# A change to a kernel

A Trainium2 kernel in Tile for eight cores. Each change is traced through the code before it is run; then its result is given, and at the end why.

## The inputs

From the reference program:

~~~python
kernel_name = 'mk_decoder_postln_d1_seqx_r4_b5c017'
~~~

The reference program's inputs, by name, type and shape, before any split over the cores:

~~~text
x: bfloat16 [16, 256, 512]
ctx_512: bfloat16 [16, 256, 128]
L0_attn_Wq: bfloat16 [512, 512]
L0_attn_bq: bfloat16 [512]
L0_attn_Wk: bfloat16 [512, 512]
L0_attn_bk: bfloat16 [512]
L0_attn_Wv: bfloat16 [512, 512]
L0_attn_bv: bfloat16 [512]
L0_attn_Wo: bfloat16 [512, 512]
L0_attn_bo: bfloat16 [512]
L0_ffn_w_gate: bfloat16 [2048, 512]
L0_ffn_w_up: bfloat16 [2048, 512]
L0_ffn_w_down: bfloat16 [512, 2048]
~~~

## The kernel

This version passes the check below.

~~~python
import numpy as np
import concourse.bass as bass
import concourse.tile as tile
from concourse import mybir
ALL = ("core_a", "core_b", "hbm")
F32 = mybir.dt.float32
BF = mybir.dt.bfloat16
F16 = mybir.dt.float16
ALU = mybir.AluOpType
ACT = mybir.ActivationFunctionType
AX = mybir.AxisListType
def input_shard_spec():
    return {
        "x": (ALL, None, None),
        "ctx_512": (ALL, None, None),
        "L0_ffn_w_gate": (ALL, None),
        "L0_ffn_w_up": (ALL, None),
        "L0_ffn_w_down": (None, ALL),
    }
def _hadamard(n):
    h = np.array([[1.0]], np.float32)
    while h.shape[0] < n:
        h = np.block([[h, h], [h, -h]])
    return h
def kernel(tc, ins, outs):
    nc = tc.nc
    groups = [list(range(8))]
    from concourse.libnrt import PhysicalAddress, get_dma_mask_from_physical, logical_to_physical_core_id
    def route(logical, node):
        me = logical_to_physical_core_id(logical, node & 1, trn_type="TRN2")
        p0 = logical_to_physical_core_id(logical - logical % 8, node & 1, trn_type="TRN2")
        return me, p0, get_dma_mask_from_physical(me, p0)
    incs = sum(bin(route(r, 0)[2]).count("1") for r in range(1, 8))
    x, ctx = ins["x"], ins["ctx_512"]
    wg, wu, wd = ins["L0_ffn_w_gate"], ins["L0_ffn_w_up"], ins["L0_ffn_w_down"]
    out = outs[0]
    h128 = _hadamard(128)
    h4 = _hadamard(4)
    hr = np.zeros((128, 4, 512), np.float32)
    for a in range(4):
        for m in range(4):
            hr[:, a, m * 128:(m + 1) * 128] = h4[a, m] * h128
    import ml_dtypes
    bfc = np.concatenate([np.eye(128, dtype=np.float32), hr.reshape(128, -1)], axis=1)
    bfc = bfc.astype(ml_dtypes.bfloat16)
    c_bf = nc.inline_tensor(bfc, name="c_bf")
    c_f16 = nc.inline_tensor(np.eye(128, dtype=np.float16), name="c_f16")
    from contextlib import ExitStack
    EPE, EACT, EDVE, EPOOL, ESP = (mybir.EngineType.PE, mybir.EngineType.Activation, mybir.EngineType.DVE,
                                   mybir.EngineType.Pool, mybir.EngineType.SP)
    es = ExitStack()
    cst = es.enter_context(tc.sbuf_pool(name="cst", bufs=1))
    ps = es.enter_context(tc.psum_pool(name="ps", bufs=1))
    slots = {}
    class Hd:
        def __init__(self, pool=None, make=None, t=None):
            self.pool, self.make, self.t = pool, make, t
            self.writers, self.users = [], []
            self.slot = None
    ops = []
    class Op:
        pass
    def op(eng, cost, fn, w=(), r=(), bonus=0.0, urgent=False, bank=None):
        o = Op()
        o.bank = bank
        o.urgent = urgent
        o.eng = eng if isinstance(eng, tuple) else (eng,)
        o.cost, o.fn, o.bonus, o.i = cost, fn, bonus, len(ops)
        o.deps = set()
        for h in r:
            o.deps.update(h.writers)
        o.new = [h for h in w if h.pool is not None and not h.users]
        for h in w:
            if h.pool is not None and h.writers:
                o.deps.add(h.writers[0])
            h.writers.append(o)
        o.uses = {*w, *r}
        for h in o.uses:
            h.users.append(o)
        o.succ = []
        for d in o.deps:
            d.succ.append(o)
        ops.append(o)
        return o
    LAT = 0.13
    LA, LP = 0.0, 12.0
    def run():
        seq, seen = [], set()
        def visit(o):
            if o not in seen:
                seen.add(o)
                for n in o.succ:
                    visit(n)
                seq.append(o)
        for o in ops:
            visit(o)
        for o in seq:
            o.cp = o.cost + max((s.cp + LAT for s in o.succ), default=0.0)
        for o in ops:
            o.prio = o.cp + o.bonus
            o.left = len(o.deps)
            o.ready = 0.0
        left = {}
        for o in ops:
            for h in o.uses:
                left[h] = left.get(h, 0) + 1
        free = {p: [(0.0, k) for k in range(n)] for p, n in slots.items()}
        engt = {}
        bank = {"w": 0.0, "r": 0.0}
        avail = [o for o in ops if o.left == 0]
        order = []
        while avail:
            best, cand = None, {}
            hold = {h.pool for o in avail if o.urgent and o.ready <= max(engt.values()) for h in o.new}
            for o in avail:
                if o.urgent:
                    if all(len(free[p]) >= sum(h.pool == p for h in o.new) for p in free) and o.ready <= max(engt.values()):
                        best = (None, o, o.ready)
                        break
                    continue
                t = max([o.ready] + [engt.get(e, 0.0) for e in o.eng])
                if o.bank:
                    t = max(t, bank["wr"[o.bank == "w"]])
                if any(h.pool in hold for h in o.new):
                    continue
                need = {}
                ok = True
                for h in o.new:
                    k = need.get(h.pool, 0)
                    fl = sorted(free[h.pool])
                    if k >= len(fl):
                        ok = False
                        break
                    t = max(t, fl[k][0])
                    need[h.pool] = k + 1
                if ok:
                    cand.setdefault(o.eng[0], []).append((t, o))
            if best is None and cand:
                pick = []
                for e, c in cand.items():
                    tm = min(t for t, _ in c) + 0.2
                    p1 = max((o.prio, -t, -o.i, o, t) for t, o in c if t <= tm)
                    c2 = [(o.prio, -t, -o.i, o, t) for t, o in c if t < p1[4] + min(p1[3].cost, LA) and o.prio > p1[0] + LP]
                    pick.append(max(c2) if c2 else p1)
                best = min(((t, -p, -i, o, t) for p, _, i, o, t in pick))[2:]
            if best is None:
                for o in avail:
                    if o.urgent and all(len(free[p]) >= sum(h.pool == p for h in o.new) for p in free):
                        best = (None, o, o.ready)
            assert best is not None, "no slot"
            _, o, t = best
            avail.remove(o)
            for h in o.new:
                free[h.pool].sort()
                _, h.slot = free[h.pool].pop(0)
            end = t + o.cost
            for e in o.eng:
                engt[e] = engt.get(e, 0.0) + o.cost if o.urgent else end
            o.t0 = t
            if o.bank:
                bank[o.bank] = max(bank[o.bank], end + 0.16)
            order.append(o)
            for h in o.uses:
                left[h] -= 1
                if left[h] == 0 and h.pool is not None:
                    free[h.pool].append((max(u.t0 + u.cost for u in h.users) + LAT, h.slot))
            for s in o.succ:
                s.left -= 1
                s.ready = max(s.ready, end + (0.0 if s.eng == o.eng == ("PE",) else 0.06 if s.eng == o.eng else 0.16 if o.eng == ("PE",) else LAT))
                if s.left == 0:
                    avail.append(s)
        place()
        for o in order:
            for h in o.new:
                h.t = h.make(h.slot)
            o.fn()
        return max(o.t0 + o.cost for o in ops)
    def psum(kind, dt=F32, shape=(128, 512)):
        return Hd(kind, lambda k: ps.tile(list(shape), dt, tag=f"{kind}{k}", name=f"{kind}{k}"))
    slots["mm"] = 7
    slots["pv"] = 3
    slots["dp"] = 1
    pvt = []
    def third(k):
        if not pvt:
            pvt.append(ps.tile([128, 3, 8, 17], F32, tag="pv0", name="pv0"))
        return pvt[0][:, k]
    dyn = es.enter_context(tc.sbuf_pool(name="dyn", bufs=1))
    placed = []
    def nbytes(shape, dt):
        n = int(np.prod(shape[1:])) * (4 if dt == F32 else 2)
        return (n + 31) // 32 * 32
    def sb(tag, n, shape, dt=BF):
        slots[tag] = n
        h = Hd(tag, None)
        h.shape, h.dt, h.nm = list(shape), dt, f"{tag}_{len(placed)}"
        h.off = None
        placed.append(h)
        return h
    top = [0]
    def early(shape, dt, name):
        h = sb(name, 1, shape, dt)
        h.pool = None
        h.off = top[0]
        top[0] += nbytes(shape, dt)
        h.t = dyn.tile(h.shape, dt, name=name, offset=h.off)
        return h
    def place():
        done = []
        for h in placed:
            h.a = -1.0 if h.off is not None else min(u.t0 for u in h.users)
            h.z = max(u.t0 + u.cost for u in h.users) + 0.3
        for h in sorted(placed, key=lambda h: h.a):
            if h.off is None:
                n = nbytes(h.shape, h.dt)
                off = 0
                for q in sorted((q for q in done if q.z > h.a), key=lambda q: q.off):
                    if q.off - off >= n:
                        break
                    off = max(off, q.off + nbytes(q.shape, q.dt))
                h.off = off
                h.make = lambda k, h=h: dyn.tile(h.shape, h.dt, name=h.nm, offset=h.off)
            done.append(h)
    def keep(shape, dt, name, pool=cst):
        return Hd(t=pool.tile(list(shape), dt, name=name))
    uid = [0]
    def small(shape=(128, 2), dt=F32):
        uid[0] += 1
        return keep(shape, dt, f"sm{uid[0]}")
    def d(n, mode=1.0, o=0.07):
        return n * 1.04e-3 / mode + o
    def a(n, o=0.07):
        return n * 0.833e-3 + o
    erl = cst
    xT = [early([128, 4, 256], BF, f"xT{i}") for i in range(2)]
    wT = {nm: early([128, 4, 512], BF, "t" + nm) for nm in ("Wq", "Wk", "Wv", "Wo")}
    ctxT = cst.tile([128, 512], BF, name="ctxT")
    raw = early([128, 3072], BF, "raw")
    bias = cst.tile([128, 4], BF, name="bias")
    brow = cst.tile([128, 2, 512], BF, name="brow")
    ident = keep([128, 128], BF, "ident")
    bof = cst.tile([128, 512], BF, name="bof")
    xnh = early([128, 4, 512], BF, "xn")
    xn = xnh.t
    ctn = cst.tile([128, 2, 2, 128], BF, name="ctn")
    kex = keep([128, 4, 8, 512], BF, "kex")
    hrt = keep([128, 4, 512], BF, "hrt")
    idf16 = keep([128, 128], F16, "idf16")
    kscr = nc.dram_tensor("kscr", [4, 2, 16, 512], BF)
    rv_ = raw.t
    sy = nc.sync
    with tc.manual_schedule(engines={EPOOL, ESP, EACT, EDVE}):
        sy.dma_start_transpose(xT[0].t[:], x[0, :, :])
        sy.dma_start_transpose(wT["Wk"].t[:], ins["L0_attn_Wk"][:, :])
        sy.dma_start_transpose(wT["Wv"].t[:], ins["L0_attn_Wv"][:, :])
        sy.dma_start_transpose(wT["Wq"].t[:], ins["L0_attn_Wq"][:, :])
        sy.dma_start_transpose(ctxT[:], ctx[:, :, :].rearrange("b t c -> (b t) c"))
        sy.dma_start(out=xn[:, 0:2, :], in_=x[0, :, :].rearrange("(s p) d -> p s d", p=128))
        sy.dma_start_transpose(xT[1].t[:], x[1, :, :])
        sy.dma_start_transpose(wT["Wo"].t[:], ins["L0_attn_Wo"][:, :])
        tbl = cst.tile([1, 2], F32, name="tbl")
        nc.vector.memset(tbl[:], 0.0)
        nc.scalar.activation(tbl[:, 1:2], tbl[:, 0:1], ACT.Exp)
        kz = kex.t[:].rearrange("p a b c -> p (a b c)").bitcast(mybir.dt.uint32)
        onesb = keep([128, 512], BF, "onesb")
        U32 = mybir.dt.uint32
        bz = brow[:].rearrange("p a f -> p (a f)").bitcast(U32)
        nc.vector.memset(onesb.t[:].bitcast(U32), 0x3F803F80)
        nc.vector.memset(bz, 0)
        nc.vector.memset(bz[32:64, :], 0x3D003D00)
        nc.vector.memset(kz[:, 0:2880], 0)
        kzf = kex.t[:].rearrange("p a b c -> p (a b c)").bitcast(F32)
        zero = cst.tile([128, 1], F32, name="zero")
        g = nc.gpsimd
        g.memset(zero[:], 0.0)
        nc.scalar.activation(kzf[:, 2880:5120], zero[:].to_broadcast([128, 2240]), ACT.Copy)
        for i, nm in enumerate(("bq", "bk")):
            g.dma_start(out=brow[0:1, i, :], in_=ins["L0_attn_" + nm][:].unsqueeze(0))
        g.dma_start(out=bias[:], in_=ins["L0_attn_bv"][:].rearrange("(t p) -> p t", p=128))
        g.dma_start(out=bof[:], in_=ins["L0_attn_bo"][:].unsqueeze(0).to_broadcast([128, 512]))
        g.memset(kz[:, 5120:8192], 0)
        vaug = keep([128, 2, 2, 8, 17], BF, "vaug")
        g.memset(vaug.t[:], 1.0)
        g.dma_start(out=kscr[:, :, :, :].rearrange("f j d t -> (f j d) t"), in_=ctxT[:])
        g.dma_start(out=ident.t[:], in_=c_bf[:, 0:128])
        sy.dma_start(out=ctn[:], in_=ctx[:, :, :].rearrange("b (t p) c -> p b t c", p=128))
        for j in range(4, 8):
            sy.dma_start(out=kex.t[16 * j:16 * j + 16, :, j, :], in_=kscr[:, j // 4, :, :].rearrange("f d t -> d f t"))
        sy.dma_start_transpose(rv_[:, 0:1024].rearrange("p (k i) -> p k i", k=4), wg[:, :])
        sy.dma_start_transpose(rv_[:, 1024:2048].rearrange("p (k i) -> p k i", k=4), wu[:, :])
        sy.dma_start_transpose(rv_[:, 2048:3072].rearrange("p (k i) -> p k i", k=2), wd[:, :])
        sy.dma_start(out=xn[:, 2:4, :], in_=x[1, :, :].rearrange("(s p) d -> p s d", p=128))
        sy.dma_start(out=hrt.t[:].rearrange("p a f -> p (a f)"), in_=c_bf[:, 128:])
        sy.dma_start(out=idf16.t[:], in_=c_f16[:])
    def ext(t, *hs):
        op("X%d" % len(ops), t, lambda: None, w=hs)
    op("ACT", 5.0, lambda: None, bonus=500)
    op("POOL", 9.5, lambda: None, bonus=500)
    ext(4.0, xT[0])
    ext(5.3, wT["Wk"])
    ext(7.5, wT["Wv"])
    ext(9.6, wT["Wq"])
    ext(15.0, wT["Wo"])
    ext(12.6, xT[1])
    ext(19.3, raw)
    kscrh = Hd()
    ext(12.5, kscrh)
    ext(25.0, hrt, idf16)
    ext(5.5, ident)
    vec, act, pe, gp = nc.vector, nc.scalar, nc.tensor, nc.gpsimd
    biasf = keep([128, 4], F32, "biasf")
    neg1 = keep([128, 1], F32, "neg1")
    nhalf = keep([128, 4], F32, "nhalf")
    ones = keep([128, 128], F32, "ones")
    def consts():
        vec.memset(nhalf.t[:], -0.5)
        vec.memset(neg1.t[:], -1.0)
        vec.memset(ones.t[:], 1.0)
    op("DVE", 4.7, consts, w=[nhalf, neg1, ones], bonus=500)
    def biases():
        vec.tensor_copy(biasf.t[:], bias[:])
    bh = Hd(t=bias)
    ext(4.5, bh)
    op("DVE", 0.1, biases, w=[biasf], r=[bh], bonus=500)
    ctnh = Hd(t=ctn)
    xnb = [Hd(), Hd()]
    ext(12.0, xnb[0])
    ext(16.5, ctnh)
    ext(23.0, xnb[1])
    xb = [sb("xb", 2, [128, 2, 512], F32) for b in range(2)]
    for b in range(2):
        for q in range(2):
            op("POOL", 1.1, lambda b=b, q=q: gp.tensor_tensor(xb[b].t[:, q, :], xn[:, 2 * b + q, :], bof[:], op=ALU.add), w=[xb[b]], r=[xnb[b], xnh], bonus=500 if b == 0 else 0)
        if b == 0:
            op("POOL", 0.6, lambda: gp.tensor_copy(vaug.t[:, :, :, :, 0:16].rearrange("p b t k d -> p (b t) k d"), ctn[:].rearrange("p b t (k d) -> p (b t) k d", d=16)), w=[vaug], r=[ctnh], bonus=20)
    def kexdma():
        for j in range(4):
            gp.dma_start(out=kex.t[16 * j:16 * j + 16, :, j, :], in_=kscr[:, j // 4, :, :].rearrange("f d t -> d f t"))
    kd = Hd()
    op("POOL", 2.2, kexdma, w=[kd], r=[kscrh], bonus=490)
    op("XK", 2.0, lambda: None, w=[kex], r=[kd])
    ksq = sb("ksq", 1, [128, 512], F32)
    op("ACT", 0.55, lambda: act.activation(ksq.t[:], ctn[:].rearrange("p b t c -> p (b t c)"), ACT.Square), w=[ksq], r=[ctnh], bonus=-40)
    kn = keep([128, 33], F32, "kn")
    def guard1():
        vec.tensor_reduce(out=kn.t[:, 0:32], in_=ksq.t[:].rearrange("p (g d) -> p g d", d=16), axis=AX.X, op=ALU.add)
        vec.tensor_reduce(out=kn.t[:, 32:33], in_=kn.t[:, 0:32], axis=AX.X, op=ALU.max)
        vec.tensor_scalar(kn.t[:, 32:33], kn.t[:, 32:33], 190.0, None, op0=ALU.is_gt)
    op("DVE", 0.95, guard1, w=[kn], r=[ksq], bonus=45)
    gps = psum("mm")
    op("PE", 0.1, lambda: pe.matmul(gps.t[0:1, 0:1], lhsT=ones.t[:, 0:1], rhs=kn.t[:, 32:33], start=True, stop=True), w=[gps], r=[kn, ones], bonus=62)
    gi = keep([1, 1], mybir.dt.int32, "gi")
    op("DVE", 0.1, lambda: vec.tensor_copy(gi.t[:], gps.t[0:1, 0:1]), w=[gi], r=[gps], bonus=62)
    flag = keep([1, 1], F32, "flagh")
    fl = []
    def loadflag():
        fl.append(nc.values_load(gi.t[0:1, 0:1], min_val=0, max_val=128))
    op(("PE", "ACT", "DVE", "POOL"), 0.15, loadflag, w=[flag], r=[gi], urgent=True)
    def layernorm(ys, outs_, tgt, bonus=0.0):
        for i, (yh, yv) in enumerate(ys):
            mv, st, rs_ = small((128, 2)), small((128, 6)), small((128, 1))
            op("DVE", 0.61, lambda st=st, yv=yv: vec.bn_stats(st.t[:], yv()), w=[st], r=[yh], bonus=bonus)
            def agg(st=st, mv=mv):
                vec.bn_aggr(mv.t[:], st.t[:])
                vec.tensor_scalar(mv.t[:, 1:2], mv.t[:, 1:2], 1e-5, None, op0=ALU.add)
            op("DVE", 0.22, agg, w=[mv], r=[st], bonus=bonus)
            op("POOL", 0.66, lambda mv=mv, rs_=rs_: gp.tensor_tensor(rs_.t[:], mv.t[:, 1:2], nhalf.t[:, 0:1], op=ALU.pow), w=[rs_], r=[mv, nhalf], bonus=bonus)
            op("DVE", 0.46, lambda i=i, yv=yv, mv=mv, rs_=rs_: vec.tensor_scalar(outs_[i](), yv(), mv.t[:, 0:1], rs_.t[:, 0:1], op0=ALU.subtract, op1=ALU.mult), w=[tgt[i]], r=[yh, rs_, mv], bonus=bonus)
    x1 = [keep([128, 2, 512], BF, f"x1_{b}") for b in range(2)]
    x1h = [[Hd(), Hd()] for b in range(2)]
    x1T = [keep([128, 4, 256], BF, f"x1T{b}") for b in range(2)]
    x1Th = [[Hd(), Hd()] for b in range(2)]
    y2 = [keep([128, 512], F32, f"y2_{u}") for u in range(4)]
    B_LIN, B_ATT, B_PRE, B_GATE, B_TAIL = (70.0, 35.0), (40.0, 30.0, 20.0, 10.0), (35.0, 33.0, 28.0, 25.0), (10.0, 8.0, 4.0, 2.0), (9.0, 6.0, 3.0, 0.0)
    def transposes(sh, src, dh, dst, evac, bonus):
        tp = psum("mm", BF, (128, 4, 128))
        def tr():
            for k in range(4):
                pe.transpose(tp.t[:, k, :], src(k), ident.t[:])
        op("PE", 0.27, tr, w=[tp], r=[sh, ident], bonus=bonus)
        if evac == "ACT":
            op("ACT", a(512), lambda: act.copy(dst(), tp.t[:]), w=[dh], r=[tp], bonus=bonus)
        else:
            op("DVE", d(512, 2), lambda: vec.tensor_copy(dst(), tp.t[:]), w=[dh], r=[tp], bonus=bonus)
    def warm():
        wp = ps.tile([128, 512], F32, tag="mm6", name="mm6")
        for _ in range(9):
            pe.matmul(wp[:], lhsT=onesb.t[:, 0:128], rhs=onesb.t[:], start=True, stop=True)
    op("PE", 3.9, warm, r=[onesb], bonus=500)
    def linattn(b):
        bo_ = B_LIN[b]
        cT = sb("cT", 2, [128, 4, 256])
        def proj(nm, ft):
            pp = psum("mm", F32, (128, 256))
            def f():
                for k in range(4):
                    pe.matmul(pp.t[:], lhsT=wT[nm].t[:, k, ft * 128:(ft + 1) * 128], rhs=xT[b].t[:, k, :], start=(k == 0), stop=(k == 3 and nm == "Wv"))
                if nm != "Wv":
                    pe.matmul(pp.t[:], lhsT=brow[:, int(nm == "Wk"), ft * 128:(ft + 1) * 128], rhs=onesb.t[:, 0:256], start=False, stop=True)
            op("PE", (0.54 if nm == "Wv" else 0.66), f, w=[pp], r=[wT[nm], xT[b], bh, onesb], bonus=bo_)
            return pp
        for ft in range(4):
            ph = {}
            for i, nm in ((1, "Wk"), (0, "Wq")):
                pp = proj(nm, ft)
                e = sb("e", 3, [128, 256])
                op("ACT", 0.36, lambda e=e, pp=pp: act.activation(e.t[:], pp.t[:], ACT.Exp, bias=neg1.t[:, 0:1]), w=[e], r=[pp, neg1], bonus=bo_)
                p_ = ph[nm] = sb("ph" + nm, 8, [128, 256])
                op("DVE", 0.34, lambda p_=p_, pp=pp, e=e: vec.scalar_tensor_tensor(p_.t[:], e.t[:], 1.0, pp.t[:], op0=ALU.min, op1=ALU.max), w=[p_], r=[pp, e], bonus=bo_)
            pv = proj("Wv", ft)
            kv = sb("kv", 4, [128, 256])
            if b == 0:
                va = sb("va", 2, [128, 256])
                op("ACT", 0.36, lambda va=va, pv=pv, ft=ft: act.activation(va.t[:], pv.t[:], ACT.Identity, bias=biasf.t[:, ft:ft + 1]), w=[va], r=[pv, biasf], bonus=bo_)
                op("DVE", 0.2, lambda kv=kv, va=va, k_=ph["Wk"]: vec.tensor_tensor(kv.t[:], va.t[:], k_.t[:], op=ALU.mult), w=[kv], r=[va, ph["Wk"]], bonus=bo_)
            else:
              op("DVE", 0.40, lambda kv=kv, pv=pv, k_=ph["Wk"], ft=ft: vec.scalar_tensor_tensor(kv.t[:], pv.t[:], biasf.t[:, ft:ft + 1], k_.t[:], op0=ALU.add, op1=ALU.mult), w=[kv], r=[pv, ph["Wk"], biasf], bonus=bo_)
            cu = sb("cu", 4, [128, 256])
            op("DVE", 0.58, lambda kv=kv, cu=cu: vec.tensor_tensor_scan(cu.t[:], onesb.t[:, 0:256], kv.t[:], 0.0, op0=ALU.mult, op1=ALU.add), w=[cu], r=[kv, onesb], bonus=bo_)
            op("DVE", 0.20, lambda cu=cu, q_=ph["Wq"], ft=ft: vec.tensor_tensor(cT.t[:, ft, :], q_.t[:], cu.t[:], op=ALU.mult), w=[cT], r=[cu, ph["Wq"]], bonus=bo_)
        ys = []
        for s in range(2):
            o_ = psum("mm")
            def wo(s=s, o_=o_):
                for k in range(4):
                    pe.matmul(o_.t[:], lhsT=cT.t[:, k, s * 128:(s + 1) * 128], rhs=wT["Wo"].t[:, k, :], start=(k == 0), stop=(k == 3))
            op("PE", 1.055, wo, w=[o_], r=[cT, wT["Wo"]], bonus=bo_)
            y = sb("y", 3, [128, 512], F32)
            op("DVE", 0.61, lambda y=y, o_=o_, s=s: vec.scalar_tensor_tensor(y.t[:], o_.t[:], 32.0 ** -0.5, xb[b].t[:, s, :], op0=ALU.mult, op1=ALU.add), w=[y], r=[o_, xb[b]], bonus=bo_)
            ys.append((y, lambda y=y: y.t[:]))
        layernorm(ys, [lambda s=s: x1[b].t[:, s, :] for s in range(2)], x1h[b], bo_)
        for s in range(2):
            transposes(x1h[b][s], lambda k, s=s: x1[b].t[:, s, k * 128:(k + 1) * 128], x1Th[b][s], lambda s=s: x1T[b].t[:, :, s * 128:(s + 1) * 128], "DVE", bo_)
    exps = []
    chain, chain2, attn = Hd(), Hd(), Hd()
    G = {nm: keep(sh, dt, nm) for nm, sh, dt in (("gP", [128, 2, 256], BF), ("gT", [128, 2, 2, 128], BF), ("gqf", [128, 128], BF), ("gkf", [128, 8, 256], BF), ("gm", [128, 2], F32), ("gat", [128, 2, 16], F32))}
    PVB = 10
    def attention(u):
        b, s = u // 2, u % 2
        bo_ = B_ATT[u]
        ts = slice(s * 128, (s + 1) * 128)
        for ft in range(4):
            po = Hd("pv", third)
            for pr in range(2):
                kvh = 2 * ft + pr
                ex = [sb("ex", 12, [128, 4, 128]) for _ in range(2)]
                for tt in range(2):
                    sc = psum("mm", F32, (128, 4, 128))
                    def scf(sc=sc, tt=tt, ft=ft, pr=pr):
                        for h in range(4):
                            pe.matmul(sc.t[:, h, :], lhsT=kex.t[:, ft, 4 * pr + h, b * 256 + tt * 128:b * 256 + tt * 128 + 128],
                                      rhs=x1T[b].t[:, ft, ts], start=True, stop=True)
                    op("PE", 0.265, scf, w=[sc, chain], r=[kex, x1Th[b][s], chain], bonus=bo_ + 3)
                    exps.append(op("ACT", a(512), lambda e=ex[tt], sc=sc: act.activation(e.t[:], sc.t[:], ACT.Exp, scale=0.25), w=[ex[tt]], r=[sc], bonus=bo_))
                def pv(ex=ex, po=po, kvh=kvh, pr=pr):
                    for h in range(4):
                        for tt in range(2):
                            pe.matmul(po.t[:, 4 * pr + h, :], lhsT=ex[tt].t[:, h, :], rhs=vaug.t[:, b, tt, kvh, :], start=(tt == 0), stop=(tt == 1))
                op("PE", 0.19, pv, w=[po, chain2], r=[*ex, vaug, chain2], bonus=bo_ + PVB, bank="w")
            fs = slice(ft * 128, ft * 128 + 128)
            rc = small((128, 8))
            op("DVE", 0.13, lambda po=po, rc=rc: vec.reciprocal(rc.t[:], po.t[:, :, 16]), w=[rc], r=[po], bonus=bo_ + PVB, bank="r")
            at = sb("at", 3, [128, 8, 16], F32)
            op("DVE", 0.21, lambda po=po, rc=rc, at=at: vec.tensor_tensor(at.t[:], po.t[:, :, 0:16], rc.t[:].unsqueeze(2).to_broadcast([128, 8, 16]), op=ALU.mult), w=[at], r=[rc, po], bonus=bo_ + PVB, bank="r")
            op("DVE", 0.21, lambda at=at, fs=fs: vec.tensor_tensor(y2[u].t[:, fs], at.t[:].rearrange("p h d -> p (h d)"), x1[b].t[:, s, fs], op=ALU.add), w=[y2[u], attn], r=[at, x1h[b][s]], bonus=bo_ + PVB)
        gs, gt, gq = psum("mm", F32, (128, 2, 256)), psum("mm", BF, (128, 2, 2, 128)), psum("mm", F32, (128, 2, 17))
        gP, gT, gqf, gkf, gm, gat = (G[k] for k in ("gP", "gT", "gqf", "gkf", "gm", "gat"))
        def fallback():
            with tc.If(fl[0] > 0):
                with tc.For_i(0, 4, 1) as ft:
                    vec.tensor_copy(gqf.t[:], x1T[b].t[:, bass.ds(ft, 1), ts].rearrange("p a f -> p (a f)"))
                    vec.tensor_copy(gkf.t[:], kex.t[:, bass.ds(ft, 1), :, b * 256:b * 256 + 256].rearrange("p a v f -> p (a v) f"))
                    for r in range(4):
                        for v in range(2):
                            pe.matmul(gs.t[:, v, :], lhsT=gqf.t[:], rhs=gkf.t[:, 2 * r + v, :], start=True, stop=True)
                        vec.tensor_reduce(out=gm.t[:], in_=gs.t[:], axis=AX.X, op=ALU.max)
                        vec.tensor_scalar(gm.t[:], gm.t[:], -0.25, None, op0=ALU.mult)
                        for v in range(2):
                            act.activation(gP.t[:, v, :], gs.t[:, v, :], ACT.Exp, scale=0.25, bias=gm.t[:, v:v + 1])
                        for v in range(2):
                            for tt in range(2):
                                pe.transpose(gt.t[:, v, tt, :], gP.t[:, v, tt * 128:(tt + 1) * 128], ident.t[:])
                        vec.tensor_copy(gT.t[:], gt.t[:])
                        for v in range(2):
                            for tt in range(2):
                                pe.matmul(gq.t[:, v, :], lhsT=gT.t[:, v, tt, :], rhs=vaug.t[:, b, tt, bass.ds(2 * ft + r // 2, 1), :], start=(tt == 0), stop=(tt == 1))
                        vec.reciprocal(gm.t[:], gq.t[:, :, 16])
                        vec.tensor_tensor(gat.t[:], gq.t[:, :, 0:16], gm.t[:].unsqueeze(2).to_broadcast([128, 2, 16]), op=ALU.mult)
                        c0 = ft * 128 + r * 32
                        vec.tensor_tensor(y2[u].t[:, bass.ds(c0, 32)], gat.t[:].rearrange("p h d -> p (h d)"), x1[b].t[:, s, bass.ds(c0, 32)], op=ALU.add)
        op(("PE", "ACT", "DVE", "POOL"), 0.2, fallback, w=[y2[u], gs, gt, gq], r=[flag, y2[u], kex, vaug, x1Th[b][s], x1h[b][s], ident], bonus=bo_, urgent=True)
    mine = keep([128, 3072], BF, "mine")
    wall = [keep([128, 8, 2048], BF, "wallA"), keep([128, 8, 1024], BF, "wallB")]
    ws = keep([128, 4], F32, "ws")
    wsh = keep([128, 2], F32, "wsh")
    def weights():
        B_ = 60.0
        wsum = keep([128, 3], F32, "wsum")
        for i in range(3):
            op("ACT", a(1024) + 0.1, lambda i=i: act.activation(mine.t[:, i * 1024:(i + 1) * 1024], raw.t[:, i * 1024:(i + 1) * 1024], ACT.Abs, accum_out=wsum.t[:, i:i + 1]), w=[wsum, mine], r=[raw], bonus=B_)
        sps = psum("mm")
        op("PE", 0.1, lambda: pe.matmul(sps.t[0:2, 0:3], lhsT=ones.t[:, 0:2], rhs=wsum.t[:], start=True, stop=True), w=[sps], r=[wsum, ones], bonus=B_)
        smine = keep([2, 4], F32, "smine")
        def cp():
            vec.memset(smine.t[:], 0.0)
            vec.tensor_copy(smine.t[:, 0:3], sps.t[0:2, 0:3])
        op("DVE", 0.2, cp, w=[smine], r=[sps], bonus=B_)
        sall = keep([2, 8, 4], F32, "sall")
        def bc0():
            with tc.collective(replica_groups=groups, shared_outs=[sall.t[:]], sems=1) as cc:
                (rs,) = cc.sems
                cc.remote_dma_broadcast_einops(sall.t[:], smine.t[:], remote_sem=rs, repeat="R p f -> S p R f")
                cc.wait_inc(rs, 16, acquire=[sall.t[:]])
        s_ = Hd()
        op("POOL", 0.5, bc0, w=[s_], r=[smine], bonus=B_)
        op("XS", 4.0, lambda: None, w=[sall], r=[s_], bonus=B_)
        bps = psum("mm")
        op("PE", 0.1, lambda: pe.matmul(bps.t[:, 0:32], lhsT=ones.t[0:1, :], rhs=sall.t[0:1, :, :].rearrange("p r f -> p (r f)"), start=True, stop=True), w=[bps], r=[sall], bonus=B_)
        ws4 = keep([128, 4], F32, "ws4")
        wsi = keep([128, 4], F32, "wsi")
        def sc_():
            vec.tensor_reduce(out=ws4.t[:], in_=bps.t[:, 0:32].rearrange("p (r f) -> p f r", r=8), axis=AX.X, op=ALU.add)
            vec.tensor_scalar(ws.t[:], ws4.t[:], 1.0 / (2048 * 512), 1e-5, op0=ALU.mult, op1=ALU.max)
            vec.reciprocal(wsi.t[:], ws.t[:])
            vec.tensor_scalar(wsh.t[:, 0:1], ws.t[:, 0:1], 0.5, None, op0=ALU.mult)
            vec.tensor_scalar(wsh.t[:, 1:2], ws.t[:, 1:2], wsh.t[:, 0:1], None, op0=ALU.mult)
        op("DVE", 0.55, sc_, w=[ws, wsi], r=[bps], bonus=B_)
        q_ = [Hd(), Hd()]
        for i in range(3):
            def qf(i=i):
                sl = slice(i * 1024, (i + 1) * 1024)
                vec.tensor_scalar(mine.t[:, sl], raw.t[:, sl], wsi.t[:, i:i + 1], 192.0, op0=ALU.mult, op1=ALU.add)
                vec.tensor_scalar(mine.t[:, sl], mine.t[:, sl], 193.0, 191.0, op0=ALU.min, op1=ALU.max)
                vec.tensor_scalar(mine.t[:, sl], mine.t[:, sl], -192.0, None, op0=ALU.add)
            op("DVE", 1.25, qf, w=[q_[i // 2]], r=[wsi, raw, mine], bonus=B_ - 5 * (i // 2))
        wcc = []
        def bc1(i, lo, hi):
            if i == 0:
                wcc.append(tc.collective(replica_groups=groups, shared_outs=[wall[0].t[:], wall[1].t[:]], sems=2))
                wcc.append(wcc[0].__enter__())
            cc = wcc[1]
            cc.remote_dma_broadcast_einops(wall[i].t[:], mine.t[:, lo:hi], remote_sem=cc.sems[i], repeat="R p f -> S p R f")
            if i == 1:
                for k in range(2):
                    cc.wait_inc(cc.sems[k], 16, acquire=[wall[k].t[:]])
                wcc[0].__exit__(None, None, None)
        w_ = [Hd(), Hd()]
        x0 = Hd()
        op("POOL", 0.5, lambda: bc1(0, 0, 2048), w=[w_[0]], r=[q_[0]], bonus=B_)
        op("XW0", 12.5, lambda: None, w=[x0], r=[w_[0]], bonus=B_)
        op("XW2", 0.1, lambda: None, w=[wall[0]], r=[x0, w_[1]], bonus=B_)
        op("POOL", 0.5, lambda: bc1(1, 2048, 3072), w=[w_[1]], r=[q_[1], w_[0]], bonus=B_)
        op("XW1", 18.5, lambda: None, w=[wall[1]], r=[w_[1]], bonus=B_ - 30)
    fin = [keep([128, 512], BF, f"fin{t}") for t in range(4)]
    ov = out[:, :, :].rearrange("(r b) (s p) d -> r (b s) p d", r=8, p=128)
    oall = cst.tile([128, 4, 8, 512], BF, name="oall")
    box = {}
    def emit(t):
        if not box:
            box["cc"] = es.enter_context(tc.collective(replica_groups=groups, shared_outs=[oall[:]], sems=4))
        cc = box["cc"]
        first = not box.get("f")
        box["f"] = True
        for arm in tc.SwitchCoreId([EPOOL, ESP], n=256):
            rank = arm.logical % 8
            if rank == 0:
                nc.sync.dma_start(out=ov[0, t, :, :], in_=fin[t].t[:])
                if first:
                    cc.wait_entry_barrier(synchronizes=[oall[:]])
                cc.wait_inc(cc.sems[t], incs, acquire=[oall[:, t, :, :]])
                nc.sync.dma_start(out=ov[1:8, t, :, :].rearrange("r p d -> p r d"), in_=oall[:, t, 1:8, :])
            else:
                me, p0, m = route(arm.logical, arm.node_id_4)
                assert me == arm.pa.phys
                pa = PhysicalAddress.from_phys(p0, node_id=arm.node_id_4)
                cc.remote_dma(oall[:, t, rank, :], fin[t].t[:], remote_sem=cc.sems[t], pid=pa.pnc, routing_id=pa.rid, dma_engine_mask=m)
    IST = ("POOL", "POOL", "POOL", None)
    TANH = (True, False, False, False)
    def ffn(u):
        b = u // 2
        bo_ = B_PRE[u]
        x2, x2T, xqT = sb("x2", 4, [128, 512]), sb("x2T", 2, [128, 4, 128]), sb("xqT", 3, [128, 4, 128])
        layernorm([(y2[u], lambda: y2[u].t[:])], [lambda: x2.t[:]], [x2], bo_)
        xh1, xh = sb("xh1", 2, [128, 2, 2, 128]), sb("xh", 2, [128, 2, 2, 128])
        def h4x():
            xa = x2.t[:].rearrange("p (a f) -> p a f", a=2)
            h1 = xh1.t[:].rearrange("p a b f -> p a (b f)")
            vec.tensor_tensor(h1[:, 0], xa[:, 0], xa[:, 1], op=ALU.add)
            vec.tensor_tensor(h1[:, 1], xa[:, 0], xa[:, 1], op=ALU.subtract)
            vec.tensor_tensor(xh.t[:, :, 0], xh1.t[:, :, 0], xh1.t[:, :, 1], op=ALU.add)
            vec.tensor_tensor(xh.t[:, :, 1], xh1.t[:, :, 0], xh1.t[:, :, 1], op=ALU.subtract)
        op("DVE", 0.95, h4x, w=[xh1, xh], r=[x2], bonus=bo_)
        transposes(xh, lambda k: xh.t[:, k // 2, k % 2, :], x2T, lambda: x2T.t[:], ("DVE", "ACT")[b], bo_)
        hp = psum("mm")
        pam, pac, pri, pdq = small((128, 1)), small((128, 1)), small((128, 1)), small((128, 1))
        def hf():
            for k in range(4):
                pe.matmul(hp.t[:, k * 128:(k + 1) * 128], lhsT=x2T.t[:, k, :], rhs=hrt.t[:, 0, 0:128], start=True, stop=True)
        op("PE", 0.265, hf, w=[hp], r=[x2T, hrt], bonus=bo_)
        op("DVE", 0.6, lambda: vec.tensor_reduce(out=pam.t[:], in_=hp.t[:], axis=AX.X, op=ALU.max, apply_absolute_value=True), w=[pam], r=[hp], bonus=bo_)
        def smf():
            vec.tensor_scalar(pac.t[:], pam.t[:], 1e-5 * 512 ** 0.5, 1.0 / 127.0, op0=ALU.max, op1=ALU.mult)
            vec.reciprocal(pri.t[:], pac.t[:])
            vec.tensor_scalar(pdq.t[:], pac.t[:], 512 ** -0.5, None, op0=ALU.mult)
        op("DVE", 0.35, smf, w=[pac, pri, pdq], r=[pam], bonus=bo_)
        q16 = sb("q16", 2, [128, 512], F16)
        if b == 0:
            op("DVE", d(512) + 0.05, lambda: vec.tensor_scalar(q16.t[:], hp.t[:], pri.t[:, 0:1], 1536.0, op0=ALU.mult, op1=ALU.add), w=[q16], r=[hp, pri], bonus=bo_)
        else:
            op("ACT", a(512) + 0.1, lambda: act.activation(q16.t[:], hp.t[:], ACT.Copy, bias=1536.0, scale=pri.t[:]), w=[q16], r=[hp, pri], bonus=bo_)
        xq = sb("xq", 2, [128, 512])
        op("DVE", 0.28, lambda: vec.tensor_scalar(xq.t[:], q16.t[:], -1536.0, pdq.t[:, 0:1], op0=ALU.add, op1=ALU.mult), w=[xq], r=[q16, pdq], bonus=bo_)
        transposes(xq, lambda k: xq.t[:, k * 128:(k + 1) * 128], xqT, lambda: xqT.t[:], ("DVE", "ACT")[b], bo_)
        bo_ = B_GATE[u]
        cur = []
        for r in (0, 2, 1, 3):
            pair = [psum("mm", F32, (128, 2, 2, 128)) for _ in range(2)]
            for off in (0, 1024):
                gq_ = pair[off // 1024]
                def gf(gq_=gq_, off=off, r=r):
                    for v in range(2):
                        for i in range(2):
                            for k in range(4):
                                pe.matmul(gq_.t[:, v, i, :], lhsT=wall[0].t[:, r + 4 * v, off + k * 256 + i * 128:off + k * 256 + i * 128 + 128], rhs=xqT.t[:, k, :], start=(k == 0), stop=(k == 3))
                op("PE", 1.055, gf, w=pair if off == 0 else [gq_], r=[xqT, wall[0]], bonus=bo_)
            sg = sb("sg", 3, [128, 2, 2, 128])
            hT = sb("hT", 14, [128, 2, 2, 128])
            if TANH[u]:
                th = sg
                tanhs.append(op("ACT", a(512, 0.16), lambda th=th, g_=pair[0]: act.activation(th.t[:], g_.t[:], ACT.Tanh, scale=wsh.t[:, 0:1]), w=[th], r=[pair[0], ws], bonus=bo_))
                gt_ = sb("gt", 2, [128, 2, 2, 128])
                op("DVE", d(512) + 0.05, lambda gt_=gt_, th=th, g_=pair[0]: vec.scalar_tensor_tensor(gt_.t[:], th.t[:], 1.0, g_.t[:], op0=ALU.add, op1=ALU.mult), w=[gt_], r=[th, pair[0]], bonus=bo_)
                ug = sb("ug", 2, [128, 2, 2, 128])
                op("ACT", a(512, 0.16), lambda ug=ug, u_=pair[1]: act.activation(ug.t[:], u_.t[:], ACT.Copy, scale=wsh.t[:, 1:2]), w=[ug], r=[pair[1], ws], bonus=bo_)
                op("DVE", d(512, 2), lambda hT=hT, ug=ug, gt_=gt_: vec.tensor_tensor(hT.t[:], ug.t[:], gt_.t[:], op=ALU.mult), w=[hT], r=[ug, gt_], bonus=bo_)
            else:
                si = op("ACT", a(512, 0.16), lambda sg=sg, g_=pair[0]: act.activation(sg.t[:], g_.t[:], ACT.Silu, scale=ws.t[:, 0:1]), w=[sg], r=[pair[0], ws], bonus=bo_)
                silus.append(si)
                ug = sb("ug", 2, [128, 2, 2, 128])
                op("ACT", a(512, 0.16), lambda ug=ug, u_=pair[1]: act.activation(ug.t[:], u_.t[:], ACT.Copy, scale=ws.t[:, 1:2]), w=[ug], r=[pair[1], ws], bonus=bo_)
                op("DVE", d(512, 2), lambda hT=hT, ug=ug, sg=sg: vec.tensor_tensor(hT.t[:], ug.t[:], sg.t[:], op=ALU.mult), w=[hT], r=[ug, sg], bonus=bo_)
            if IST[u]:
                hi = sb("hT", 14, [128, 2, 2, 128])
                en = gp if IST[u] == "POOL" else vec
                def bi(hi=hi, hT=hT, en=en):
                    en.tensor_tensor(hi.t[:, :, 0], hT.t[:, :, 0], hT.t[:, :, 1], op=ALU.add)
                    en.tensor_tensor(hi.t[:, :, 1], hT.t[:, :, 0], hT.t[:, :, 1], op=ALU.subtract)
                op(IST[u], 1.2 if IST[u] == "POOL" else 2 * d(256, 2), bi, w=[hi], r=[hT], bonus=bo_)
                hT = hi
            h4 = sb("hT", 14, [128, 2, 2, 128])
            def b4(h4=h4, hT=hT):
                vec.tensor_tensor(h4.t[:, 0], hT.t[:, 0], hT.t[:, 1], op=ALU.add)
                vec.tensor_tensor(h4.t[:, 1], hT.t[:, 0], hT.t[:, 1], op=ALU.subtract)
            op("DVE", 2 * d(256, 2), b4, w=[h4], r=[hT], bonus=bo_)
            cur.append(h4)
        for last, pairs in ((False, ((0, 1), (2, 3))), (True, ((0, 2), (1, 3)))):
            nxt = [None] * 4
            for i0, i1 in pairs:
                lo, hi = cur[i0], cur[i1]
                n2 = [sb("hf", 8, [128, 2, 2, 128]) if last else sb("hT", 14, [128, 2, 2, 128]) for _ in range(2)]
                def bf(n2=n2, lo=lo, hi=hi):
                    vec.tensor_tensor(n2[0].t[:], lo.t[:], hi.t[:], op=ALU.add)
                    vec.tensor_tensor(n2[1].t[:], lo.t[:], hi.t[:], op=ALU.subtract)
                op("DVE", 2 * d(512, 2), bf, w=n2, r=[lo, hi], bonus=bo_)
                nxt[i0], nxt[i1] = n2
            cur = nxt
        hcur = {r: (cur[(0, 2, 1, 3)[r % 4]], r // 4) for r in range(8)}
        bs = B_TAIL[u]
        t = u
        if True:
            am2, ac, ri, dq = small((128, 4)), small((128, 1)), small((128, 1)), small((128, 1))
            yp = [psum("mm", F32, (128, 2, 256)) for _ in range(4)]
            for half in range(4):
                def hm(half=half, yp=yp):
                    for j in range(2):
                        for k in range(2):
                            hh, v = hcur[2 * half + j]
                            if IST[u]:
                                pe.matmul(yp[half].t[:, j, k * 128:(k + 1) * 128], lhsT=hh.t[:, v, k, :], rhs=hrt.t[:, 0, 0:128], start=True, stop=True)
                                continue
                            pe.matmul(yp[half].t[:, j, :], lhsT=hh.t[:, v, k, :], rhs=hrt.t[:, k, 0:256], start=(k == 0), stop=(k == 1))
                op("PE", 0.265 if IST[u] else 0.527, hm, w=yp if half == 0 else [yp[half]], r=[hcur[2 * half + j][0] for j in range(2)] + [hrt], bonus=bs)
                op("DVE", d(512), lambda half=half, yp=yp, am2=am2: vec.tensor_reduce(out=am2.t[:, half:half + 1], in_=yp[half].t[:].rearrange("p a b -> p (a b)"), axis=AX.X, op=ALU.max, apply_absolute_value=True), w=[am2], r=[yp[half]], bonus=bs)
            def sm1(am2=am2, ac=ac, ri=ri):
                vec.tensor_reduce(out=ac.t[:], in_=am2.t[:], axis=AX.X, op=ALU.max)
                vec.tensor_scalar(ac.t[:], ac.t[:], 1e-5 * 2048 ** 0.5, 1.0 / 127.0, op0=ALU.max, op1=ALU.mult)
                vec.reciprocal(ri.t[:], ac.t[:])
            op("DVE", 0.3, sm1, w=[ac, ri], r=[am2], bonus=bs)
            op("DVE", 0.1, lambda ac=ac, dq=dq: vec.tensor_scalar(dq.t[:], ac.t[:], ws.t[:, 2:3], 2048 ** -0.5, op0=ALU.mult, op1=ALU.mult), w=[dq], r=[ac, ws], bonus=bs)
            hqT = []
            for half in range(2):
                hq = sb("hq", 8, [128, 1024], F16)
                for q in range(2):
                    if t == 3 and half == 1:
                        op("DVE", d(512) + 0.06, lambda hq=hq, half=half, yp=yp, ri=ri, q=q: vec.tensor_scalar(hq.t[:, q * 512:(q + 1) * 512], yp[2 * half + q].t[:].rearrange("p a b -> p (a b)"), ri.t[:, 0:1], 1536.0, op0=ALU.mult, op1=ALU.add), w=[hq], r=[yp[2 * half + q], ri], bonus=bs)
                        continue
                    op("ACT", a(512) + 0.1, lambda hq=hq, half=half, yp=yp, ri=ri, q=q: act.activation(hq.t[:, q * 512:(q + 1) * 512], yp[2 * half + q].t[:].rearrange("p a b -> p (a b)"), ACT.Copy, bias=1536.0, scale=ri.t[:]), w=[hq], r=[yp[2 * half + q], ri], bonus=bs)
                tp = psum("mm", F16, (128, 8, 128))
                def tq(tp=tp, hq=hq):
                    for j in range(8):
                        pe.transpose(tp.t[:, j, :], hq.t[:, j * 128:(j + 1) * 128], idf16.t[:])
                op("PE", 0.53, tq, w=[tp], r=[hq, idf16], bonus=bs)
                hT_ = sb("hqT", 8, [128, 8, 128])
                if t < 2 or (t == 3 and half == 0):
                    op("ACT", a(1024), lambda hT_=hT_, tp=tp: act.activation(hT_.t[:], tp.t[:], ACT.Copy, bias=-1536.0), w=[hT_], r=[tp], bonus=bs)
                else:
                    op("DVE", d(1024, 2), lambda hT_=hT_, tp=tp: vec.tensor_scalar(hT_.t[:], tp.t[:], -1536.0, None, op0=ALU.add), w=[hT_], r=[tp], bonus=bs)
                hqT.append(hT_)
            dp = Hd("dp", lambda k: ps.tile([128, 512], F32, tag="pv0", name="pv0")) if u % 2 == 0 else psum("mm")
            dch = Hd()
            for half in range(4):
                def df(half=half, dp=dp, hqT=hqT):
                    for j in range(4):
                        a_ = 4 * half + j
                        pe.matmul(dp.t[:], lhsT=hqT[half // 2].t[:, a_ % 8, :], rhs=wall[1].t[:, a_ // 2, (a_ % 2) * 512:(a_ % 2 + 1) * 512], start=(a_ == 0), stop=(a_ == 15))
                op("PE", 1.05, df, w=[dp, dch], r=[hqT[half // 2], wall[1], dch, attn], bonus=bs)
            y3 = sb("y", 3, [128, 512], F32)
            op("DVE", 0.62, lambda y3=y3, dp=dp, dq=dq: vec.scalar_tensor_tensor(y3.t[:], dp.t[:], dq.t[:], x2.t[:], op0=ALU.mult, op1=ALU.add), w=[y3], r=[dp, dq, x2], bonus=bs)
            layernorm([(y3, lambda y3=y3: y3.t[:])], [lambda t=t: fin[t].t[:]], [fin[t]], bs)
            op("POOL", 1.0, lambda t=t: emit(t), r=[fin[t]], bonus=bs)
    silus, tanhs = [], []
    linattn(0)
    weights()
    linattn(1)
    for u in range(4):
        attention(u)
    for u in range(4):
        ffn(u)
    table = keep([1, 2], F32, "table")
    def silu_table():
        act.activation(table.t[:, 1:2], tbl[:, 0:1], ACT.Silu)
    tb = op("ACT", 1.5, silu_table, w=[table], bonus=60)
    for e in exps + tanhs:
        tb.deps.add(e)
        e.succ.append(tb)
    for si in silus:
        si.deps.add(tb)
        tb.succ.append(si)
    with tc.manual_schedule(engines={EPE, EACT, EDVE, EPOOL}):
        total = run()
    es.close()
~~~

## The check

Each version is built for the chip and then run in the instruction-level simulator with its race detector on. The run must end, and the outputs must be finite and agree with the reference within bounds. A version can fail by a data race, a semaphore race, a deadlock, NaN or inf, wrong values, a read of memory that it has not written, or a refusal by the build. The simulator fills memory that was never written with NaN and refuses most reads of bytes that still belong to an earlier tile. Tile gives a tile its slot at its first write; tiles of one tag take their slots in the order in which the code first writes them, while other ready work may be reordered; a deadlock over slots is found when the kernel is built.

## Change 1, to the kernel above

~~~diff
--- before.py
+++ after.py
@@ -448,8 +448,9 @@
                     sc = psum("mm", F32, (128, 4, 128))
                     def scf(sc=sc, tt=tt, ft=ft, pr=pr):
                         for h in range(4):
-                            pe.matmul(sc.t[:, h, :], lhsT=kex.t[:, ft, 4 * pr + h, b * 256 + tt * 128:b * 256 + tt * 128 + 128],
-                                      rhs=x1T[b].t[:, ft, ts], start=True, stop=True)
+                            qd = 32 * (2 * pr + h // 2)
+                            pe.matmul(sc.t[:, h, :], lhsT=kex.t[qd:qd + 32, ft, 4 * pr + h, b * 256 + tt * 128:b * 256 + tt * 128 + 128],
+                                      rhs=x1T[b].t[qd:qd + 32, ft, ts], start=True, stop=True)
                     op("PE", 0.265, scf, w=[sc, chain], r=[kex, x1Th[b][s], chain], bonus=bo_ + 3)
                     exps.append(op("ACT", a(512), lambda e=ex[tt], sc=sc: act.activation(e.t[:], sc.t[:], ACT.Exp, scale=0.25), w=[ex[tt]], r=[sc], bonus=bo_))
                 def pv(ex=ex, po=po, kvh=kvh, pr=pr):
~~~

### Trace

1. One hunk, in `scf` of `attention(u)`. It adds `qd = 32 * (2 * pr + h // 2)` and slices both operands to partitions `qd:qd + 32`, as `kex.t[qd:qd + 32, ft, 4 * pr + h, ...]` and `x1T[b].t[qd:qd + 32, ft, ts]`. K falls from 128 to 32. The output `sc.t[:, h, :]`, its tag `mm{k}`, and the flags `start=True, stop=True` stay. No semaphore, pool tag or allocation is touched.

2. Do the 32 rows hold everything the product needs? `kex` is filled by `kex.t[16 * j:16 * j + 16, :, j, :]` from `kscr[:, j // 4, :, :]`, for j 4..7 on the sync queue and j 0..3 in `kexdma`. For index j, only rows 16j..16j+15 are nonzero. With j = 4·pr + h:
   - pr=0, h=0: rows 0..15, qd=0.
   - pr=0, h=1: rows 16..31, qd=0.
   - pr=0, h=2: rows 32..47, qd=32.
   - pr=0, h=3: rows 48..63, qd=32.
   - pr=1, h=0: rows 64..79, qd=64.
   - pr=1, h=3: rows 112..127, qd=96.

   Each block lies inside its slice, and the dropped rows were zeros from the `kz`/`kzf` fills. The arithmetic is the same sum, so wrong values from missing rows are excluded.

3. Are all bytes read written first? The slices are subsets of what was read before, under the same handles: `r=[kex, x1Th[b][s], chain]`. `x1T` is written in full width by the DVE evacuation in `transposes`. No new name appears except `qd`, a Python integer bound inside the loop.

4. Are the operands legal? lhsT is [32, 128] and rhs is [32, 128], both bf16 and both starting at the same partition. The starts are 0, 32, 64 and 96. The Trainium skill's TensorE page lists 0/32/64/96 as row tile positions and measures four K=32 row tiles. The output starts at partition 0 with 128 columns. No refusal follows from this.

5. Which array tiles and banks do the matmuls of one `scf` use? `sc` is `psum("mm", F32, (128, 4, 128))`: 4·128·4 = 2048 bytes, exactly one bank. All four h write that bank on all 128 partitions, hence all four quadrants, at columns 0..127, 128..255, 256..383 and 384..511.
   - pr=0: h=0,1 run on row tile 0; h=2,3 on row tile 32.
   - pr=1: h=0,1 run on row tile 64; h=2,3 on row tile 96.

   In the previous version each matmul took all 128 rows, so no two could share the array.

6. Does anything hold h=2 until h=1 has finished writing? Between them in `scf` there is only the Python loop. Both are on TensorE with disjoint columns, so no data dependency arises. `chain` and `op` order whole `scf` calls at emission and place no wait between the matmuls inside one. The four matmuls sit on one queue, and the TensorE page states that matmuls start and end in program order, yet matmuls on different row groups run concurrently, starting about 4 ns apart. Queue order therefore does not keep their writes apart in time.

7. Is concurrent writing at disjoint columns allowed? The Trainium skill's PSUM page says that different row tiles may not access the same bank at once, that software must keep them apart, and that such writes into one bank × quadrant raise the collision error at four or more fp32 columns. Here each writes 128 columns. Tile gives two TensorE instructions queue order only, which is enough except across row tiles; separate PSUM tiles would be one cure. The h=1 to h=2 boundary is thus an unordered pair on one bank, first met in the first `scf` (u=0, ft=0, pr=0, tt=0) and repeated in each of the 4·4·2·2 = 64 calls.

8. Do the accumulation flags add another fault? Each h is a one-matmul group with `start=True`. Clearing the bank's bits harms nothing, as no later matmul adds to an earlier column range.

9. Does the neighbouring work add conflicts? The ACT Exp reads `sc` after all four matmuls, through Tile's tracking of the tile. `pv` still uses K=128 and another bank, so it occupies all row groups. The fallback reads `kex` in full and is unchanged.

10. Weighing: values, coverage and operand starts hold. The one fault is two row tiles writing one PSUM bank with nothing between them, present in every score group on every schedule. The forecast is a PSUM bank conflict reported as a data race; the remaining doubt is whether the detector models row tile concurrency.

Verdict before the run: it fails with a data race (chance of passing: 17 in 100).

### Result

The version failed with a data race.

~~~text
concourse.bass_interp.WorkerRaceCondition: Worker process crashed during simulation: 1 (exit code 1), 2 (exit code 1), 3 (exit code 1), 4 (exit code 1), 5 (exit code 1), 6 (exit code 1), 7 (exit code 1), 8 (exit code 1)
Worker 1 raised bass_rust.PsumBankConflict: PSUM bank conflict (core 0): PE WRITE(mm4_549) and the earlier PE WRITE(mm4_549) both use PSUM bank 5, partitions 0-31, and nothing orders them: the earlier instruction is PE instruction #250 and engine PE is only synchronized with PE instructions through #236. PSUM collision: two Tensor Engine matmuls from different row tiles (stationary operands at SBUF partitions 0 and 32, tiling mode 32x128) write the same PSUM bank quadrant (partitions 0-127 and 0-127) without ordering. The PE array runs different row tiles of one tiling mode concurrently; on tr [cut]
Prior Instruction I-551 :  PE Matmult out=[dt.float32@mm4_549_set+128:[[512, 128], [1, 128]]] in=[dt.bfloat16@x1T0_171_set:[[1024, 32], [1, 128]], dt.bfloat16@kex_117_set+512:[[16384, 32], [1, 128]]] start_tensor_calc=True stop_tensor_calc=True tile_size=(32, 128) tile_position=(0, 0) ldweights=False  layer=timed_kernel
Current Instruction I-552 :  PE Matmult out=[dt.float32@mm4_549_set+256:[[512, 128], [1, 128]]] in=[dt.bfloat16@x1T0_171_set+32768:[[1024, 32], [1, 128]], dt.bfloat16@kex_117_set+525312:[[16384, 32], [1, 128]]] start_tensor_calc=True stop_tensor_calc=True tile_size=(32, 128) tile_position=(32, 0) ldweights=False  layer=timed_kernel
Prior Instruction Traceback:
File "kernel.py", line 741, in kernel
total = run()
File "kernel.py", line 176, in run
o.fn()
File "kernel.py", line 452, in scf
pe.matmul(sc.t[:, h, :], lhsT=kex.t[qd:qd + 32, ft, 4 * pr + h, b * 256 + tt * 128:b * 256 + tt * 128 + 128],
Current Instructi
~~~

## Trying a fix

Step 7 found this: instructions I-551 (h=1, tile_position (0, 0)) and I-552 (h=2, (32, 0)) both write mm4_549 in bank 5. Giving each row tile its own `sc`, holding its two heads for both `tt`, keeps the 32-row products and the bank count.

~~~diff
--- before.py
+++ after.py
@@ -445,17 +445,18 @@
                 kvh = 2 * ft + pr
                 ex = [sb("ex", 12, [128, 4, 128]) for _ in range(2)]
-                for tt in range(2):
+                for rt in range(2):
                     sc = psum("mm", F32, (128, 4, 128))
-                    def scf(sc=sc, tt=tt, ft=ft, pr=pr):
-                        for h in range(4):
-                            qd = 32 * (2 * pr + h // 2)
-                            pe.matmul(sc.t[:, h, :], lhsT=kex.t[qd:qd + 32, ft, 4 * pr + h, b * 256 + tt * 128:b * 256 + tt * 128 + 128],
-                                      rhs=x1T[b].t[qd:qd + 32, ft, ts], start=True, stop=True)
+                    def scf(sc=sc, rt=rt, ft=ft, pr=pr):
+                        qd = 32 * (2 * pr + rt)
+                        for h in (2 * rt, 2 * rt + 1):
+                            for tt in range(2):
+                                pe.matmul(sc.t[:, 2 * (h % 2) + tt, :], lhsT=kex.t[qd:qd + 32, ft, 4 * pr + h, b * 256 + tt * 128:b * 256 + tt * 128 + 128],
+                                          rhs=x1T[b].t[qd:qd + 32, ft, ts], start=True, stop=True)
                     op("PE", 0.265, scf, w=[sc, chain], r=[kex, x1Th[b][s], chain], bonus=bo_ + 3)
-                    exps.append(op("ACT", a(512), lambda e=ex[tt], sc=sc: act.activation(e.t[:], sc.t[:], ACT.Exp, scale=0.25), w=[ex[tt]], r=[sc], bonus=bo_))
+                    exps.append(op("ACT", a(512), lambda e=ex[rt], sc=sc: act.activation(e.t[:], sc.t[:], ACT.Exp, scale=0.25), w=[ex[rt]], r=[sc], bonus=bo_))
                 def pv(ex=ex, po=po, kvh=kvh, pr=pr):
                     for h in range(4):
                         for tt in range(2):
-                            pe.matmul(po.t[:, 4 * pr + h, :], lhsT=ex[tt].t[:, h, :], rhs=vaug.t[:, b, tt, kvh, :], start=(tt == 0), stop=(tt == 1))
+                            pe.matmul(po.t[:, 4 * pr + h, :], lhsT=ex[h // 2].t[:, 2 * (h % 2) + tt, :], rhs=vaug.t[:, b, tt, kvh, :], start=(tt == 0), stop=(tt == 1))
                 op("PE", 0.19, pv, w=[po, chain2], r=[*ex, vaug, chain2], bonus=bo_ + PVB, bank="w")
             fs = slice(ft * 128, ft * 128 + 128)
~~~

Each live `sc` is written by one row tile only, and its bank is reused after the ACT Exp that waited for those matmuls. Two banks, four matmuls per call, 64 calls and all tile sizes stay. The new risk is the index map: `pv` reads `ex[h // 2]` at `2 * (h % 2) + tt`, exactly where head h and half `tt` were put. A conflict hidden behind the first remains possible, but none is visible in the printed lines. Chance of passing: 90 in 100.

The patched version passed the check.

The run confirms that the patch cures the fault: each `sc` now takes matmuls from one row tile, and the `pv` indices follow. It was not run on a chip. All 32-row products stay and no wait is added inside a call. The four matmuls of one call now share a row tile, so different row tiles can meet only across calls. One call could also write both `sc` tiles alternately, as long as each tile takes one row tile only.

## Why change 1 failed

The rule is on the Trainium skill's PSUM page: different row tiles must not write one PSUM bank at the same time, and software has to keep them apart. Before the change each score matmul spanned all 128 rows, so the array never held two row tiles. A chip would be harmed: that page reports error 1004 for such writes at four or more fp32 columns, and each matmul here writes 128.

The trace in hindsight. The forecast before the run was right, and steps 5 to 7 decided it. The result settles step 10's doubt: the detector does model row tile concurrency. The 64 calls of step 7 recount as 4·4·2·2, and the patched version keeps that count. The row blocks of step 2 agree with `kex.t[16 * j:16 * j + 16, :, j, :]`, and the patched version's pass bears them out, since its products still use 32 rows. Step 9 holds as well: `pv` does use K=128 and another bank.

To carry over. When the operands of matmuls are cut to partition slices that put them on different row tiles, check whether two such matmuls write the same PSUM bank and quadrant with nothing but queue order between them; queue order on TensorE does not separate them, even at disjoint columns.
